# A change to a kernel

A Trainium2 kernel in raw Bass. Each change is traced through the code before it is run; then its result is given, and at the end why.

## The inputs

From the reference program:

~~~python
kernel_name = 'mk_vit_tower_cls_d1_tok_img512_r4_3752cc'
~~~

The reference program's inputs, by name, type and shape:

~~~text
x: float32 [64, 2, 104, 104]
cls_tok: float32 [1, 1, 128]
L0_tok_gamma: float32 [10, 104, 104]
L0_tok_beta: float32 [10, 104, 104]
L0_tok_W: float32 [128, 10, 8, 8]
L0_tok_b: float32 [128]
L0_attn_Wq: float32 [64, 128]
L0_attn_Wk: float32 [64, 128]
L0_attn_Wv: float32 [128, 128]
L0_attn_Wgk1: float32 [16, 128]
L0_attn_Wgk2: float32 [64, 16]
L0_attn_bgk2: float32 [64]
L0_attn_gnorm_w: float32 [32]
L0_attn_Wg: float32 [128, 128]
L0_attn_Wo: float32 [128, 128]
L0_ffn_router_w: float32 [128, 8]
L0_ffn_w1: float32 [8, 128, 512]
L0_ffn_b1: float32 [8, 512]
L0_ffn_w2: float32 [8, 512, 128]
L0_ffn_b2: float32 [8, 128]
L0_ffn_gamma: float32 [8, 128]
L0_ffn_beta: float32 [8, 128]
~~~

## The kernel

This version passes the check below. Parts that the changes do not touch are left out, as marked.

~~~python
from contextlib import ExitStack
import numpy as np
import concourse.bass as bass
from concourse import mybir
DT = mybir.dt
ALU = mybir.AluOpType
ACT = mybir.ActivationFunctionType
AX_X = mybir.AxisListType.X
F32, F16, BF16, I32, U32 = DT.float32, DT.float16, DT.bfloat16, DT.int32, DT.uint32
BATCH, CH, SIDE, PATCH, HALF = 64, 2, 104, 8, 4
GRID = SIDE // PATCH
HGRID = GRID + 1
ROWLEN = PATCH * SIDE
NSHIFT = 5
E_DIM = 128
TOK = GRID * GRID + 1
CHUNK = TOK // 2
NTOK = BATCH * TOK
GROUP = 8
NGROUP = BATCH // GROUP
MROWS, HROWS = GROUP * GRID, GROUP * HGRID
GTOK = GROUP * TOK
PAIRS = BATCH // 2
GPAIRS = GROUP // 2
PT = 2 * TOK
PTILES = -(-PT // 128)
PREST = PT - 128 * (PTILES - 1)
PCOLS = 128 * PTILES
NH, HK, HV = 4, 16, 32
NK = NH * HK
ROWS = 4
NEXP, FF = 8, 512
FC = FF // 128
YBUF = 8
PART_ROWS = NTOK // 128
SUM_ROWS = 5
NSUM = PART_ROWS // SUM_ROWS
SPACER = 256
XBUF = 8
SLOT = 256
REGION = NTOK + SLOT
NTILE = (2 * NTOK + NEXP * (SLOT - 1)) // SLOT
NTILE += NTILE % 2
XW = 130
# ... lines 45 to 48 left out
N_CONCAT = float(CH * NSHIFT * SIDE * SIDE)
EPS_TOK, EPS_LN, EPS_GN, EPS_FFN = 1e-7, 1e-5, 1e-5, 1e-6
# ... lines 51 to 59 stand in the diff
        at += n
    return cols, at
def const_array():
    cols, width = const_layout()
# ... lines 64 to 68 left out
    wt = np.array([1 if m in (0, HGRID - 1) else 2 for m in range(HGRID)] * GROUP, np.float32)
    img_h = np.repeat(np.arange(GROUP), HGRID)
    img_m = np.concatenate([np.repeat(np.arange(GROUP), GRID), np.full(HROWS - MROWS, -1)])
    for k, img in enumerate((img_h, img_m)):
# ... lines 73 to 103 left out
class Chain:
    def __init__(self, eng, sem):
        self.eng, self.sem, self.base, self.n = eng, sem, 0, 0
# ... lines 107 to 112 left out
    def step(self, ins):
        self.n += 1
        ins.then_inc(self.sem, 1)
    def settle(self):
        self.eng.wait_ge(self.sem, self.base + self.n)
        apart(self.eng)
# ... lines 119 to 121 left out
def build(nc, a, out_rows):
    cols, cwidth = const_layout()
    xs_dram = nc.dram_tensor("x_slots", (NEXP * REGION + SLOT, XW), F32, kind="Internal").ap()
    h1_dram = nc.dram_tensor("h1_rows", (NTOK, E_DIM), F32, kind="Internal").ap()
    y_dram = nc.dram_tensor("y_tokens", (2 * NTOK, E_DIM), F32, kind="Internal").ap()
    with ExitStack() as ctx:
# ... lines 128 to 131 left out
        cst = sb("cst", [128, cwidth])
# ... lines 133 to 135 left out
        ident = con("ident")
        eps = con("eps")
        h = sb("h", [128, PAIRS, PTILES, E_DIM])
        wt = sb("wt", [128, NSHIFT, E_DIM])
# ... lines 140 to 142 left out
        wproj = sb("wproj", [128, 6, E_DIM])
        nbgk = sb("nbgk", [128, 1])
        gnorm = sb("gnorm", [128, 1])
        rw = sb("rw", [128, NEXP])
# ... lines 147 to 150 left out
            def take(self, *shape, dt=F32):
                n = int(np.prod(shape))
                words = n if dt in (F32, I32, U32) else (n + 1) // 2
                v = self.home[:, self.at:self.at + words]
                self.at += words
                assert self.at <= self.end, self.at
                if dt is not F32:
                    v = v.bitcast(dt)
                if len(shape) > 1:
                    names = " ".join(f"d{i}" for i in range(len(shape)))
                    v = v.rearrange(f"p ({names}) -> p {names}", **{f"d{i}": s for i, s in enumerate(shape)})
                return v
# ... lines 163 to 165 left out
        xm = [A0.take(CH * ROWLEN) for _ in range(2)]
        xh = [A0.take(CH * ROWLEN) for _ in range(2)]
        xmn = [A0.take(GRID, CH * PATCH, PATCH) for _ in range(2)]
        xhn = [A0.take(HGRID, CH * PATCH, PATCH) for _ in range(2)]
        xe = A0.take(2, CH * PATCH, PATCH)
        sqj = A0.take(CH * ROWLEN, dt=BF16)
        gam_t = A0.take(NSHIFT, GRID, GRID)
        st = sb("st", [128, 24])
        h_words = PAIRS * PTILES * E_DIM
        AP_ = Arena(h[:, :, :, :].rearrange("p a c n -> p (a c n)"), GPAIRS * PTILES * E_DIM, h_words)
        wn = AP_.take(NSHIFT, CH * PATCH * PATCH)
        wn2 = AP_.take(6, E_DIM)
# ... lines 178 to 184 stand in the diff
        A1 = Arena()
        xn = A1.take(PTILES, E_DIM)
        xn_t = A1.take(PT)
        e_gk = A1.take(PT)
        e_dk, l_dk, cum, grow = (A1.take(TOK) for _ in range(4))
# ... lines 190 to 216 left out
        pad_i = A1.take(NEXP, dt=I32)
        pad_row = A1.take(2, XW)
# ... lines 219 to 222 left out
        A2.at = PHASE1_WORDS
# ... lines 224 to 227 left out
        at = A2.at
        A3 = Arena()
        A3.at = at - NEXP * FF
# ... lines 231 to 234 left out
        A3.at = at
        hid.append(A3.take(FC, SLOT))
        assert A3.at <= ARENA_WORDS - SPACER
        A3.at = 0
# ... lines 239 to 244 left out
        y_tok = [A3.take(SUM_ROWS, 2, E_DIM) for _ in range(YBUF)]
# ... lines 246 to 248 left out
        tile_tab = sb("tile_tab", [1, XBUF * NBLOCK], I32)
        expert_tab = sb("expert_tab", [1, NBLOCK, 2 * XBUF], I32)
# ... lines 251 to 257 stand in the diff
            "ln2_stats ln2_rstd xn2_ready xn2t_ps xn2t_sb lg_ps om_ready dif_ready edif_ready rk_ps "
            "slots_ready rank_used lg_ready max_ready best_ready pos_ready gate_done row_copied sc0 sc1 sc2 sc3 "
            "base_ready og_ready nb1_ready nb2_ready w1_loaded fw_loaded w1_upper w1_split "
            "cnt_ready cnt_ps tab_f_ready tab_ps pad_first pad_ready tab_ready pad_gone pad_stored xs0 "
            "xs1 xs2 xs3 xs4 xs5 xs6 xs7 norm_ready scl_ready gate_ready bns3_ready xt_ps xhi_ready xlo_ready "
# ... lines 263 to 269 stand in the diff
        SPARE[:] = [sem("passed")]
        block = ctx.enter_context(nc.Block())
        x_sl_loaded = [S[f"xs{n}"] for n in range(XBUF)]
# ... lines 273 to 279 stand in the diff
        RANKS = LOGITS + NEXP * PTILES
        def pairs(eng, chain, base, step):
            for p in range(PAIRS + LAST_LAG):
                def at(lag, work, *args):
                    q = p - lag
                    if 0 <= q < PAIRS:
# ... lines 286 to 291 left out
        def tiles(eng, chain, base, steps, step):
            experts, loads = [], []
            def iteration(i, u, n):
                if n == 0:
                    regs = [eng.alloc_register(name=f"expert_{len(loads)}_{r}") for r in range(2 * XBUF)]
# ... lines 297 to 315 left out
            for i in range(STEADY_TILES.stop, NTILE + LAST_TILE_LAG):
                chain.start(base)
# ... lines 318 to 323 stand in the diff
            for e in range(NEXP):
                sp.dma_start(w2_sb[:, e], a["L0_ffn_w2"][e].rearrange("(c f) n -> f c n", c=FC)).then_inc(S["fw_loaded"], 16)
            for dst, name in ((b2_all, "L0_ffn_b2"), (gam_all, "L0_ffn_gamma"), (bet_all, "L0_ffn_beta")):
                src = a[name].rearrange("(o e) n -> o e n", o=1).to_broadcast([128, NEXP, E_DIM])
                sp.dma_start(dst, src).then_inc(S["fw_loaded"], 16)
            sp.wait_ge(S["pad_ready"], 2)
# ... lines 330 to 332 left out
            with sp.Fori(0, PAIRS) as p:
                sp.wait_ge(S["h1_ready"], p + 1)
                full = 128 * (PTILES - 1)
                sp.dma_start(h1_dram[bass.ds(p * PT, full), :].rearrange("(c r) n -> r c n", r=128),
# ... lines 337 to 349 stand in the diff
                sp.wait_ge(sc, 32 * PTILES * PAIRS // ROWS)
            sp.wait_ge(S["pad_gone"], 16 * NEXP)
            def load(i, n):
                need(sp, S["y_ready"], i - XBUF + 1)
                r = sp.value_load(tile_tab[0:1, bass.ds(i, 1)], min_val=0, max_val=NEXP * REGION)
                sp.dma_start(x_sl[n], xs_dram[bass.ds(r, SLOT), :].rearrange("(s p) w -> p s w", s=2))\
                  .then_inc(x_sl_loaded[n], 16)
            for n in range(XBUF):
                load(n, n)
            sp.wait_ge(S["h1_stored"], 32 * PAIRS)
# ... lines 360 to 363 left out
            for i in range(NTILE // XBUF * XBUF, NTILE):
                load(i, i % XBUF)
            for gone in y_gone:
                sp.wait_ge(gone, 32 * (NTILE // 2))
            y_part = y_dram.rearrange("(p j k) n -> p j k n", p=128, k=2)
# ... lines 369 to 404 stand in the diff
                load_group(2 * k, 0)
                load_group(2 * k + 1, 1)
# ... lines 407 to 413 stand in the diff
                pool.dma_start(nbgk[NK * i:NK * i + NK, :], a["L0_attn_bgk2"].rearrange("(n o) -> n o", o=1))\
                    .then_inc(S["small_loaded"], 16)
            for hd in range(NH):
                pool.dma_start(gnorm[HV * hd:HV * hd + HV, :], a["L0_attn_gnorm_w"].rearrange("(n o) -> n o", o=1))\
                    .then_inc(S["small_loaded"], 16)
            for t in (gx[0][:, :, :, 0:1], gx[1][:, :, :, 0:1], gx_all[0][:, :, GTOK:], gx_all[1][:, :, GTOK:]):
                pool.memset(t, 0.0).then_inc(S["cleared"], 1)
            def after(name, pair, each=1, part=1):
                if pair < PAIRS:
                    pool.wait_ge(S[name], each * pair + part)
            def scatter(p, n):
# ... lines 425 to 427 left out
                for t in range(PTILES):
                    rows = 128 if t < PTILES - 1 else PREST
                    for k in range(2):
# ... lines 431 to 442 left out
                        pool.indirect_dma_start(
                            xs_dram, bass.IndirectOffsetOnAxis(ap=slot_i[n][0:rows, t, k:k + 1], axis=0),
                            row[n][0:rows, k, t, :], None).then_inc(scattered[n], 16)
            pool.wait_ge(S["base_ready"], 1)
            pool.memset(pad_row[:, :, 0:129], 0.0).then_inc(S["pad_ready"], 1)
            pool.memset(pad_row[:, :, 129:130], float(PAD_ID)).then_inc(S["pad_ready"], 1)
# ... lines 449 to 451 left out
            pool.wait_ge(S["pad_gone"], 16 * NEXP)
# ... lines 453 to 469 left out
            pool.wait_ge(S["tab_ready"], 1)
            tiles(pool, Chain(pool, None), 0, 0, tile_iteration)
# ... lines 472 to 513 stand in the diff
                if k == 0:
                    pe.wait_ge(S["xmn_done"], g + 1)
# ... lines 516 to 523 left out
            def y_tiles(g, par, k):
                if k == 0:
                    pe.wait_ge(S["tr_free"], 8 * g + 8)
                for j in range(2 * k, 2 * k + 2):
                    pair, t = j // PTILES, j % PTILES
                    q = GPAIRS * g + pair
                    if t == 0:
                        need(pe, S["h_added"], q - len(TOKEN_BANKS) + 1)
                        if q == 1:
                            pe.wait_ge(S["bt_ready"], 1)
# ... lines 534 to 539 left out
            def stats(g):
                pe.wait_ge(S["dsum_done"], g + 1)
                pe.wait_ge(S["asum_done"], g + 1)
                need(pe, S["var_done"], g)
                x0 = cols["stat_all"][0]
                x1 = cols["stat_edge"][0]
                for k in range(2):
                    o = ps[6][0:HROWS, 2 * k:2 * k + 2]
                    pe.matmul(o, cst[0:HROWS, x0 + k * HROWS:x0 + (k + 1) * HROWS], st[0:HROWS, 0:2], start=True, stop=False)
                    ins = pe.matmul(o, cst[0:HROWS, x1 + k * HROWS:x1 + (k + 1) * HROWS], st[0:HROWS, 2:4],
                                    start=False, stop=True)
                ins.then_inc(S["stat_ps"], 1)
            def group(g, par, tr=True, y=True, stat=True):
# ... lines 553 to 579 stand in the diff
                    ins = pe.transpose(ps[0][:, 128 * t:128 * t + 128], xn[:, t, :], ident)
                ins.then_inc(S["xnt_ps"], 1)
# ... lines 582 to 587 stand in the diff
                                        xn_t[:, TOK * i:TOK * i + TOK], start=True, stop=True, tile_position=(0, NK * i))
                ins.then_inc(S["qk_ps"], 1)
            def project_g(p, par):
                pe.wait_ge(S["xnt_sb"], p + 1)
                pe.matmul(ps[0][:, 0:PT], wproj[:, 3, :], xn_t, start=True, stop=True).then_inc(S["g_ps"], 1)
# ... lines 593 to 611 left out
            def keys(p, par):
                pe.wait_ge(S["qk_ready"], 3 * p + 3)
                need(pe, S["state_ready"], p)
                pe.transpose(ps[6][0:CHUNK, 0:128], kd[par][:, chunk(0)], ident).then_inc(S["kt_ps"], 1)
# ... lines 616 to 668 left out
            def ranks(p, par):
# ... lines 670 to 673 left out
                for t in range(PTILES):
                    rows = 128 if t < PTILES - 1 else PREST
# ... lines 676 to 680 left out
            def iteration(at):
# ... lines 682 to 691 left out
                at(2, attention_out)
# ... lines 693 to 704 stand in the diff
            copies = []
            def own(e):
                copies.append(pe.alloc_register(name=f"expert_copy_{len(copies)}"))
                pe.reg_mov(copies[-1], e)
                return bass.RuntimeValue.of_register_unchecked(copies[-1], min_val=0, max_val=NEXP - 1)
# ... lines 710 to 745 left out
            tiles(pe, Chain(pe, None), 0, 0, tile_iteration)
# ... lines 747 to 759 stand in the diff
                    for s in range(NSHIFT):
                        dst = (gam_t[:, s] if k == 0 else
                               bet_t[:, s, 1:TOK].rearrange("p (i j) -> p i j", i=GRID))[:, :, j0:j1]
                        ins = dve.tensor_copy(dst, src[:, s])
                        if ready and (half, s) == (1, NSHIFT - 1):
                            ins.then_inc(S[ready], 1)
                        else:
                            ch.step(ins)
# ... lines 768 to 791 stand in the diff
                dve.wait_ge(x_loaded[par], 16 * GROUP_DMAS * (u + 1))
                need(dve, S["xen_done"], g)
                need(dve, S["asum_done"], g)
                need(dve, S["stat_ps"], g)
                x3 = xh[par][0:HROWS, :].rearrange("r (cp w) -> r cp w", w=SIDE)
                ch.link(dve.tensor_copy(xe[0:HROWS, 0, :, HALF:PATCH], x3[:, :, 0:HALF]))
                dve.tensor_copy(xe[0:HROWS, 1, :, 0:HALF], x3[:, :, SIDE - HALF:SIDE]).then_inc(S["edge_done"], 1)
                dve.wait_ge(S["edge_done"], g + 1)
                dve.tensor_reduce(st[0:HROWS, 2:3], xe[0:HROWS].rearrange("r a b c -> r (a b c)"), AX_X, ALU.add)\
                   .then_inc(S["dsum_done"], 1)
            def stats_small(g):
                dve.wait_ge(S["stat_ps"], g + 1)
                m = st[0:HROWS, 4:8].rearrange("r (k a) -> r k a", k=2)
                ch.link(dve.tensor_scalar(st[0:HROWS, 4:8], ps[6][0:HROWS, 0:4], 1.0 / N_CONCAT, None, ALU.mult))
                ch.link(dve.tensor_tensor(st[0:HROWS, 8:10], m[:, :, 0], m[:, :, 0], ALU.mult))
                dve.tensor_tensor(st[0:HROWS, 10:12], m[:, :, 1], st[0:HROWS, 8:10], ALU.subtract).then_inc(S["var_done"], 1)
            def shifts(g):
                m = st[0:HROWS, 4:8].rearrange("r (k a) -> r k a", k=2)
                dve.wait_ge(S["rstd0_done"], g + 1)
                need(dve, S["xmn_done"], g)
                need(dve, S["xhn_done"], g)
                need(dve, S["xen_done"], g)
                dve.scalar_tensor_tensor(st[0:HROWS, 16:18], m[:, :, 0], -1.0, st[0:HROWS, 14:16],
                                         ALU.mult, ALU.mult).then_inc(S["nb_done"], 1)
# ... lines 816 to 820 left out
            def scale_fill(g, par, k):
# ... lines 822 to 824 left out
                def put(s, j0, j1, src):
                    dst = gx[par][:, s, :, 1:TOK].rearrange("p b (i j) -> p b i j", i=GRID)[:, :, :, j0:j1]
# ... lines 827 to 842 left out
            def tokens_out(g, k):
                dve.wait_ge(S["y_full"], GPAIRS * g + k + 1)
                src = ps[TOKEN_BANKS[(GPAIRS * g + k) % len(TOKEN_BANKS)]][:, 0:PCOLS].rearrange("p (t n) -> p t n", t=PTILES)
                hp = h[:, bass.ds(GPAIRS * g + k, 1), :, :].rearrange("p o t n -> p (o t) n")
                dve.tensor_tensor(hp, src, bt[:, :, :], ALU.add).then_inc(S["h_added"], 1)
            def ln1_stats(g, k):
                dve.wait_ge(S["h_added"], GPAIRS * g + k + 1)
# ... lines 850 to 859 left out
            def group(g, par, base, u, tr=True, y=True, stat=True):
                ch.start(base)
                for k in range(8):
                    if k == 1 and stat:
                        stats_sums(g + 1, 1 - par, u)
                    if k == 4 and stat:
                        stats_small(g + 1)
                    if k in (3, 4, 6, 7) and y:
                        tokens_out(g - 1, (3, 4, 6, 7).index(k))
                    if k == 5 and stat:
# ... lines 870 to 875 stand in the diff
                        ln1_stats(g - 1, (5, 7).index(k))
                    if k == 6 and stat:
                        normalise_edges(g + 1, 1 - par)
                if not tr:
                    for k in range(2, GPAIRS):
# ... lines 881 to 901 stand in the diff
            dbase += group(NGROUP, 0, dbase, NGROUP // 2, tr=False, stat=False)
# ... lines 903 to 908 stand in the diff
                for t in range(PTILES):
                    ch.step(dve.bn_stats(bns2[:, t], h[:, bass.ds(p, 1), t, :].rearrange("p o n -> p (o n)")))
                ch.settle()
# ... lines 912 to 916 left out
            def ln2_shift(p, par):
                dve.wait_ge(S["ln2_rstd"], p + 1)
                dve.scalar_tensor_tensor(nb2, mv2[:, :, 0], -1.0, rstd2, ALU.mult, ALU.mult).then_inc(S["nb2_ready"], 1)
            def scan(p, par):
                dve.wait_ge(S["l_ready"], p + 1)
                need(dve, S["e_ready"], 2 * p)
                dve.tensor_tensor_scan(cum, con("reset"), l_dk, 0.0, ALU.mult, ALU.add).then_inc(S["scan_done"], 1)
            def decayed(p, par):
# ... lines 925 to 927 left out
                for n in range(2):
                    dve.scalar_tensor_tensor(qd[par][:, n, :], ps[1][:, TOK:2 * TOK], con("eo")[:, n:n + 1], decay[par],
                                             ALU.mult, ALU.mult).then_inc(S["qk_ready"], 1)
                dve.tensor_tensor(kd[par], ps[1][:, 2 * TOK:3 * TOK], grow, ALU.mult).then_inc(S["qk_ready"], 1)
            def masked(p, par, n):
# ... lines 933 to 935 left out
                src = ps[2 + i][R, 0:PT].rearrange("p (c e t) -> p c e t", c=2, e=2)
                dst = att[R, 2 * duo:2 * duo + 2, 2 * i:2 * i + 2, :].rearrange("p e c t -> p c e t")
# ... lines 938 to 982 left out
            def one_hot(p, par):
                dve.wait_ge(S["best_ready"], p + 1)
                ch.link(dve.tensor_copy(ef[:], mi[:, :, 0:2]))
                x0, x1 = cols["expert"]
# ... lines 987 to 1034 left out
            ch.link(dve.tensor_copy(base[:, :], con("region")))
            ch.link(dve.memset(om[:, PTILES:PTILES + 1], 0.0))
            ch.link(dve.memset(o_f[:, PT:PCOLS], 0.0))
            dve.tensor_copy(ids[:, :], con("tokid")).then_inc(S["base_ready"], 1)
            dve.wait_ge(S["base_ready"], 1)
            ch.link(dve.tensor_copy(earlier_tok, con("before")))
# ... lines 1041 to 1043 left out
            dve.tensor_tensor(cnt[:, :], base[:, :], con("region"), ALU.subtract).then_inc(S["cnt_ready"], 1)
            dve.wait_ge(S["cnt_ps"], 1)
            ch.link(dve.tensor_copy(cnt_all, ps[0][:, 0:NEXP]))
            ch.link(dve.tensor_tensor(pad_f[0:1, :], cnt_all[0:1, :], con("region", 1), ALU.add))
            dve.tensor_copy(pad_i[0:1, :], pad_f[0:1, :]).then_inc(S["pad_first"], 1)
# ... lines 1049 to 1054 left out
            tile_no = con("slotid")[:, 0:1]
# ... lines 1056 to 1135 left out
            for c in range(NSUM):
                dve.wait_ge(y_loaded[c % YBUF], 16 * (c // YBUF) + 16)
                rows = h1_rows[:, SUM_ROWS * E_DIM * c:SUM_ROWS * E_DIM * (c + 1)].rearrange("p (j n) -> p j n", n=E_DIM)
                for k in range(2):
                    dve.tensor_tensor(rows, rows, y_tok[c % YBUF][:, :, k, :], ALU.add).then_inc(S["sum_ready"], 1)
                    dve.wait_ge(S["sum_ready"], 2 * c + k + 1)
# ... lines 1142 to 1158 stand in the diff
                act.wait_ge(x_loaded[par], 16 * GROUP_DMAS * (u + 1))
                need(act, S["stat_ps"], g)
                act.activation(sqj[0:HROWS, :], xh[par][0:HROWS, :], ACT.Square,
                               accum_out=st[0:HROWS, 1:2]).then_inc(S["ach"], 1)
                act.wait_ge(S["ach"], base + 1)
                act.activation(sqj[0:HROWS, :], xh[par][0:HROWS, :], ACT.Identity,
                               accum_out=st[0:HROWS, 0:1]).then_inc(S["ach"], 1)
                act.wait_ge(S["ach"], base + 2)
                act.wait_ge(S["edge_done"], g + 1)
                act.activation(sqj[0:HROWS, 0:256], xe[0:HROWS].rearrange("r a b c -> r (a b c)"), ACT.Square,
                               accum_out=st[0:HROWS, 3:4]).then_inc(S["asum_done"], 1)
            def rstd(g, base):
# ... lines 1171 to 1174 left out
                act.activation(st[0:HROWS, 12:14], st[0:HROWS, 10:12], ACT.Ln, bias=eps[0:HROWS, 0:1]).then_inc(S["ach"], 1)
                act.wait_ge(S["ach"], base + 3)
                act.activation(st[0:HROWS, 14:16], st[0:HROWS, 12:14], ACT.Exp, scale=-0.5).then_inc(S["rstd0_done"], 1)
            def normalise(g, par):
                act.wait_ge(S["nb_done"], g + 1)
                need(act, S["tr_full"], 8 * g - 12)
                act.activation(xmn[par][0:MROWS], xm[par][0:MROWS, :].rearrange("r (cp j q) -> r j cp q", j=GRID, q=PATCH),
                               ACT.Identity, bias=st[0:MROWS, 17:18], scale=st[0:MROWS, 15:16]).then_inc(S["xmn_done"], 1)
                need(act, S["tr_full"], 8 * g - 8)
                mid = xh[par][0:HROWS, :].rearrange("r (cp w) -> r cp w", w=SIDE)[:, :, HALF:SIDE - HALF]
                act.activation(xhn[par][0:HROWS, 1:GRID], mid.rearrange("r cp (n q) -> r n cp q", q=PATCH), ACT.Identity, bias=st[0:HROWS, 16:17],
                               scale=st[0:HROWS, 14:15]).then_inc(S["xhn_done"], 1)
            def group(g, par, u, stat=True):
                nu = u + par
                if stat:
                    stats_squares(g + 1, 1 - par, nu, 3 * (g + 1))
                    rstd(g + 1, 3 * (g + 1))
                    normalise(g + 1, 1 - par)
# ... lines 1193 to 1198 left out
            R = slice(0, CHUNK)
# ... lines 1200 to 1297 left out
            act.wait_ge(S["ln1_stats"], PAIRS)
            ach.start(3 * NGROUP)
            ach.link(act.activation(rs1, mv1[:, :, 1], ACT.Ln, bias=eps[:, 1:2]))
# ... lines 1301 to 1306 stand in the diff
                m = n % 2
                act.wait_ge(S["xt_ps"], i + 1)
                need(act, S["h_ps"], 4 * (i - 1))
                act.activation(x_hi[m], ps[m][:, 0:SLOT], ACT.Copy).then_inc(S["xhi_ready"], 1)
# ... lines 1311 to 1330 left out
            for c in range(NSUM):
                act.wait_ge(S["sum_ready"], 2 * c + 2)
                part = slice(SUM_ROWS * E_DIM * c, SUM_ROWS * E_DIM * (c + 1))
# ... lines 1334 to 1356 left out
~~~

## The check

Each version is built for the chip and then run in the instruction-level simulator with its race detector on. The run must end, and the outputs must be finite and agree with the reference within bounds. A version can fail by a data race, a semaphore race, a deadlock, NaN or inf, wrong values, a read of memory that it has not written, or a refusal by the build. The simulator fills memory that was never written with NaN and refuses most reads of bytes that still belong to an earlier tile.

## Change 1, to the kernel above

~~~diff
--- before.py
+++ after.py
@@ -51,9 +51,9 @@
 def const_layout():
     cols, at = {}, 0
     for name, n in (
-        ("ident", 128), ("stat_all", 2 * HROWS), ("stat_edge", 2 * HROWS), ("causal", CHUNK),
+        ("ident", 128), ("stat_all", 2 * HROWS), ("stat_edge", 2 * HROWS), ("eps", 8), ("causal", CHUNK),
         ("eo", 2), ("meanv", 128), ("before", 128), ("reset", TOK),
-        ("cls_sel", PCOLS), ("expert", 8), ("region", 8), ("eps", 8), ("tokid", PTILES), ("slotid", 2),
+        ("cls_sel", PCOLS), ("expert", 8), ("region", 8), ("tokid", PTILES), ("slotid", 2),
         ("tiles_k", 43), ("one_row", 128),
     ):
         cols[name] = (at, at + n)
@@ -178,7 +178,7 @@
         wgk1 = AP_.take(E_DIM)
         wgk2t = AP_.take(E_DIM)
         bc = AP_.take(E_DIM)
-        bet_t = AP_.take(NSHIFT, PCOLS)
+        bet_t, bt_t = AP_.take(NSHIFT, TOK), AP_.take(PCOLS)
         gb = [AP_.take(CH * ROWLEN) for _ in range(2)]
         b1_n = AP_.take(128)
         gbp = [AP_.take(GRID, CH * PATCH, PATCH) for _ in range(2)]
@@ -251,7 +251,7 @@
         b1_t = sb("b1_t", [128, NEXP * FC])
         ps = [ctx.enter_context(nc.psum_tensor(f"ps{i}", [128, 512], F32)) for i in range(8)]
         names = (
-            "c_loaded cleared wn_loaded gam_loaded bet_loaded w_loaded small_loaded xl0 xl1 edge_done dsum_done asum_done "
+            "c_loaded c_rest cleared wn_loaded gam_loaded bet_loaded w_loaded small_loaded xl0 xl1 edge_done dsum_done asum_done "
             "stat_ps var_done h_out h1_stored h1_loaded ln1_stats ln1_rstd xn_ready xnt_ps xnt_sb qk_ps carry_ps g_ps v_ps "
             "l_ready scan_done e_ready g_copied g_ready v_ready qk_ready sc_ps att_ready kt_ps kt_ready "
             "st_ps state_ready o_ps sq_ready ms_ps lms_ready u_ready fac_ready o_ready ao_ps h1_ready "
@@ -263,7 +263,7 @@
             "h_ps h_ready w2_ps xb_ready t_ready rstd3_stats rstd3_ready y_ready yg0 yg1 yl0 yl1 yl2 yl3 "
             "yl4 yl5 yl6 yl7 sum_ready rstd0_done nb_done xmn_done xhn_done tr_full tr_free y_full "
             "spaced h_added dch ach xen_done wn_ps wt_ready gam_flat gam_ps gam_ready bet_flat bet_ps bet_ready "
-            "w_ps gk2_ready gk_ps w_ready bt_ps bt_ready "
+            "w_ps gk2_ready gk_ps w_ready bt_ps bt_copied bt_turned bt_ready "
         ).split()
         S = {n: sem(n) for n in names}
         x_loaded = [S["xl0"], S["xl1"]]
@@ -273,7 +273,7 @@
         scattered = [S[f"sc{n}"] for n in range(ROWS)]
         y_gone = [S["yg0"], S["yg1"]]
         TOKEN_BANKS = (4, 5, 7)
-        CLEAR_ST, CLEAR_XH0, CLEAR_XE, CLEAR_XH1, CLEAR_BET, CLEAR_ALL = 1, 2, 3, 4, 5, 9
+        CLEAR_ST, CLEAR_XH0, CLEAR_XE, CLEAR_XH1, CLEAR_BET, CLEAR_ALL = 1, 2, 3, 4, 6, 10
         y_loaded = [S[f"yl{n}"] for n in range(YBUF)]
         LAST_LAG = 5
         LOGITS = PCOLS
@@ -318,6 +318,14 @@
                 iteration(i, i // XBUF, i % XBUF)
                 base += chain.n
             return base
+        def pad_experts(eng, experts):
+            eng.wait_ge(S["pad_first"], 1)
+            regs = [eng.alloc_register(name=f"pad_first_{e}") for e in experts]
+            eng.load(regs, pad_i[0:1, experts[0]:experts[-1] + 1])
+            for r in regs:
+                first = bass.RuntimeValue.of_register_unchecked(r, min_val=0, max_val=NEXP * REGION - SLOT)
+                eng.dma_start(xs_dram[bass.ds(first, SLOT), :].rearrange("(p s) w -> p (s w)", s=2),
+                              pad_row.rearrange("p s w -> p (s w)")).then_inc(S["pad_gone"], 16)
         def expert_sync(sp):
             sp.wait_ge(S["y_full"], PAIRS)
             sp.dma_start(w1_raw, a["L0_ffn_w1"].rearrange("e d f -> d e f")).then_inc(S["w1_loaded"], 16)
@@ -337,13 +345,7 @@
                              h[:, bass.ds(p, 1), 0:PTILES - 1, :].rearrange("p o c n -> p (o c) n")).then_inc(S["h1_stored"], 16)
                 sp.dma_start(h1_dram[bass.ds(p * PT + full, PREST), :],
                              h[0:PREST, bass.ds(p, 1), PTILES - 1, :].rearrange("p o n -> p (o n)")).then_inc(S["h1_stored"], 16)
-            sp.wait_ge(S["pad_first"], 1)
-            regs = [sp.alloc_register(name=f"pad_first_{e}") for e in range(NEXP)]
-            sp.load(regs, pad_i[0:1, :])
-            for r in regs:
-                first = bass.RuntimeValue.of_register_unchecked(r, min_val=0, max_val=NEXP * REGION - SLOT)
-                sp.dma_start(xs_dram[bass.ds(first, SLOT), :].rearrange("(s p) w -> p s w", s=2), pad_row)\
-                  .then_inc(S["pad_gone"], 16)
+            pad_experts(sp, range(0, NEXP // 2))
             sp.wait_ge(S["tab_ready"], 1)
             sp.wait_ge(S["w1_split"], NEXP)
             for sc in scattered:
@@ -369,36 +371,50 @@
             for c in range(NSUM):
                 need(sp, S["sum_ready"], 2 * (c - YBUF + 1))
                 sp.dma_start(y_tok[c % YBUF], y_part[:, SUM_ROWS * c:SUM_ROWS * c + SUM_ROWS]).then_inc(y_loaded[c % YBUF], 16)
+        def half_rows(eng, g, par, b):
+            img = a["x"][bass.ds(g * GROUP + b, 1)]
+            eng.dma_start(xh[par][HGRID * b + 1:HGRID * b + GRID, :].rearrange("m (c r) -> m c r", c=CH),
+                          img[:, :, HALF:SIDE - HALF, :].rearrange("o c (m p) w -> (o m) c (p w)", p=PATCH))\
+               .then_inc(x_loaded[par], 16)
+        def edge_rows(eng, g, par):
+            edge = HALF * SIDE
+            imgs = a["x"][bass.ds(g * GROUP, GROUP)]
+            for m, r0, at in ((0, 0, edge), (HGRID - 1, SIDE - HALF, 0)):
+                eng.dma_start(
+                    xh[par][m:m + (GROUP - 1) * HGRID + 1:HGRID, :].rearrange("b (c r) -> b c r", c=CH)[:, :, at:at + edge],
+                    imgs[:, :, r0:r0 + HALF, :].rearrange("b c p w -> b c (p w)"),
+                ).then_inc(x_loaded[par], 16)
         @block.sync
         def _(sp):
-            sp.dma_start(cst[:], a["consts"]).then_inc(S["c_loaded"], 16)
-            sp.dma_start(wn[:, :, :], a["L0_tok_W"].rearrange("e (s c) p q -> e s (c p q)", c=CH)).then_inc(S["wn_loaded"], 16)
+            part = cols["causal"][0]
+            sp.dma_start(cst[:, 0:part], a["consts"][:, 0:part]).then_inc(S["c_loaded"], 16)
+            def main_rows(g, par, b):
+                img = a["x"][bass.ds(g * GROUP + b, 1)]
+                sp.dma_start(xm[par][GRID * b:GRID * b + GRID, :].rearrange("i (c r) -> i c r", c=CH),
+                             img.rearrange("o c (i p) w -> (o i) c (p w)", p=PATCH)).then_inc(x_loaded[par], 16)
+            sp.wait_ge(S["cleared"], CLEAR_XH0)
+            for b in range(GROUP):
+                main_rows(0, 0, b)
             for s in range(NSHIFT):
                 sp.dma_start(gb[0][GRID * s:GRID * s + GRID, :].rearrange("i (c r) -> i c r", c=CH),
                              a["L0_tok_gamma"][CH * s:CH * s + CH].rearrange("c (i p) w -> i c (p w)", p=PATCH))\
                   .then_inc(S["gam_loaded"], 16)
+            sp.dma_start(wn[:, :, :], a["L0_tok_W"].rearrange("e (s c) p q -> e s (c p q)", c=CH)).then_inc(S["wn_loaded"], 16)
+            for dst, src in (
+                (bc[0:1, :], a["L0_tok_b"].rearrange("(o n) -> o n", o=1)), (bc[1:2, :], a["cls_tok"][0]),
+                (wn2[0:NK, 0, :], a["L0_attn_Wq"]), (wn2[0:NK, 1, :], a["L0_attn_Wk"]), (wgk1[0:16, :], a["L0_attn_Wgk1"]),
+                (wn2[:, 3, :], a["L0_attn_Wg"]), (wn2[:, 4, :], a["L0_attn_Wv"]), (wn2[:, 5, :], a["L0_attn_Wo"]),
+                (rw[:, :], a["L0_ffn_router_w"]), (b1_n[0:NEXP * FC, :], a["L0_ffn_b1"].rearrange("e (c f) -> (e c) f", c=FC)),
+            ):
+                sp.dma_start(dst, src).then_inc(S["w_loaded"], 16)
+            sp.dma_start(cst[:, part:], a["consts"][:, part:]).then_inc(S["c_rest"], 16)
             def load_group(g, par):
                 need(sp, S["xmn_done"], g - 1)
                 need(sp, S["xhn_done"], g - 1)
                 for b in range(GROUP):
-                    img = a["x"][bass.ds(g * GROUP + b, 1)]
-                    sp.dma_start(
-                        xm[par][GRID * b:GRID * b + GRID, :].rearrange("i (c r) -> i c r", c=CH),
-                        img.rearrange("o c (i p) w -> (o i) c (p w)", p=PATCH),
-                    ).then_inc(x_loaded[par], 16)
-                    sp.dma_start(
-                        xh[par][HGRID * b + 1:HGRID * b + GRID, :].rearrange("m (c r) -> m c r", c=CH),
-                        img[:, :, HALF:SIDE - HALF, :].rearrange("o c (m p) w -> (o m) c (p w)", p=PATCH),
-                    ).then_inc(x_loaded[par], 16)
-                edge = HALF * SIDE
-                imgs = a["x"][bass.ds(g * GROUP, GROUP)]
-                for m, r0, at in ((0, 0, edge), (HGRID - 1, SIDE - HALF, 0)):
-                    sp.dma_start(
-                        xh[par][m:m + (GROUP - 1) * HGRID + 1:HGRID, :].rearrange("b (c r) -> b c r", c=CH)[:, :, at:at + edge],
-                        imgs[:, :, r0:r0 + HALF, :].rearrange("b c p w -> b c (p w)"),
-                    ).then_inc(x_loaded[par], 16)
-            sp.wait_ge(S["cleared"], CLEAR_XH0)
-            load_group(0, 0)
+                    main_rows(g, par, b)
+                    half_rows(sp, g, par, (b + GROUP // 2) % GROUP)
+                edge_rows(sp, g, par)
             sp.wait_ge(S["cleared"], CLEAR_XH1)
             load_group(1, 1)
             with sp.Fori(1, NGROUP // 2) as k:
@@ -407,7 +423,7 @@
             expert_sync(sp)
         @block.gpsimd
         def _(pool):
-            for t in (st[:, :], xh[0], xe, xh[1], bet_t):
+            for t in (st[:, :], xh[0], xe, xh[1], bet_t, bt_t):
                 pool.memset(t, 0.0).then_inc(S["cleared"], 1)
             pool.dma_start(wn2[0:NK, 2, 0:16], a["L0_attn_Wgk2"]).then_inc(S["small_loaded"], 16)
             for i in range(2):
@@ -472,42 +488,44 @@
         @block.tensor
         def _(pe):
             pe.wait_ge(S["c_loaded"], 16)
-            pe.wait_ge(S["wn_loaded"], 16)
-            for s in range(NSHIFT):
-                ins = pe.transpose(ps[s // 4][:, 128 * (s % 4):128 * (s % 4) + 128], wn[:, s, :], ident)
-            ins.then_inc(S["wn_ps"], 1)
             def patch_transposes(k, flat, done):
                 pe.wait_ge(S[flat], 1)
                 for j in range(GRID):
                     ins = pe.transpose(ps[2 + 2 * k + j // 7][:, 65 * (j % 7):65 * (j % 7) + 65],
                                        gbp[k][0:65, j].rearrange("r a b -> r (a b)"), ident[0:65, 0:65])
                 ins.then_inc(S[done], 1)
+            def token_weights():
+                pe.wait_ge(S["wn_loaded"], 16)
+                for s in range(NSHIFT):
+                    ins = pe.transpose(ps[s // 4][:, 128 * (s % 4):128 * (s % 4) + 128], wn[:, s, :], ident)
+                ins.then_inc(S["wn_ps"], 1)
             def weight_transposes():
                 pe.wait_ge(S["w_loaded"], 16 * N_WLOADS)
                 pe.wait_ge(S["small_loaded"], 16 * N_SMALL)
-                for n, (w, rows) in enumerate(((0, NK), (1, NK), (3, 128), (4, 128))):
-                    pe.transpose(ps[7][:, 128 * n:128 * n + rows], wn2[0:rows, w, :], ident[0:rows, 0:rows])
-                pe.transpose(ps[1][:, 128:256], wn2[:, 5, :], ident)
-                pe.transpose(ps[1][:, 256:256 + NEXP * FC], b1_n[0:NEXP * FC, :], ident[0:NEXP * FC, 0:NEXP * FC])
-                pe.transpose(ps[1][0:16, 320:320 + NK], wn2[0:NK, 2, 0:16], ident[0:NK, 0:NK]).then_inc(S["w_ps"], 1)
+                pe.transpose(ps[5][:, 454:454 + NEXP * FC], b1_n[0:NEXP * FC, :], ident[0:NEXP * FC, 0:NEXP * FC])
+                pe.transpose(ps[5][0:16, 390:390 + NK], wn2[0:NK, 2, 0:16], ident[0:NK, 0:NK])
+                at = 0
+                for w, rows in ((0, NK), (1, NK), (3, 128), (4, 128), (5, 128)):
+                    ins = pe.transpose(ps[7][:, at:at + rows], wn2[0:rows, w, :], ident[0:rows, 0:rows])
+                    at += rows
+                ins.then_inc(S["w_ps"], 1)
             def decay_weights():
                 pe.wait_ge(S["gk2_ready"], 1)
+                pe.matmul(ps[4][:, 256:256 + NK], wgk1[0:16, :], wgk2t[0:16, 0:NK], start=True, stop=True).then_inc(S["gk_ps"], 1)
+            def beta_products():
+                pe.wait_ge(S["c_rest"], 16)
                 pe.wait_ge(S["wt_ready"], 2)
-                pe.matmul(ps[0][:, 0:NK], wgk1[0:16, :], wgk2t[0:16, 0:NK], start=True, stop=True).then_inc(S["gk_ps"], 1)
-            def beta_tokens(t):
-                if t == 0:
-                    pe.wait_ge(S["wt_ready"], 2)
-                    pe.wait_ge(S["bet_ready"], 1)
-                o = ps[5][:, 128 * t:128 * t + 128]
+                pe.wait_ge(S["bet_ready"], 1)
+                o = ps[4][:, 0:TOK]
                 for s in range(NSHIFT):
-                    pe.matmul(o, bet_t[:, s, 128 * t:128 * t + 128], wt[:, s, :], start=s == 0, stop=False)
+                    pe.matmul(o, wt[:, s, :], bet_t[:, s, :], start=s == 0, stop=False)
                 x0, _y = cols["cls_sel"]
-                ins = pe.matmul(o, cst[0:2, x0 + 128 * t:x0 + 128 * t + 128], bc[0:2, :], start=False, stop=True)
-                if t == PTILES - 1:
-                    ins.then_inc(S["bt_ps"], 1)
-            patch_transposes(0, "gam_flat", "gam_ps")
-            patch_transposes(1, "bet_flat", "bet_ps")
-            weight_transposes()
+                pe.matmul(o, bc[0:2, :], cst[0:2, x0:x0 + TOK], start=False, stop=True).then_inc(S["bt_ps"], 1)
+            def beta_turn():
+                pe.wait_ge(S["bt_copied"], 2)
+                for t in range(PTILES):
+                    ins = pe.transpose(ps[5][:, 128 * t:128 * t + 128], bt_t[:, 128 * t:128 * t + 128], ident)
+                ins.then_inc(S["bt_turned"], 1)
             fills = [[[(xmn[par][0:MROWS, j], MROWS) for j in range(*f)] for f in MAIN_FILLS] +
                      [[(xhn[par][0:HROWS, n], HROWS) for n in range(*f)] for f in HALF_FILLS] for par in range(2)]
             def transpose_fill(g, par, k):
@@ -553,27 +571,35 @@
                 for k in range(8):
                     if tr:
                         transpose_fill(g, par, k)
+                    if (g, k) == (1, 0):
+                        beta_turn()
                     if k == 3 and stat:
                         stats(g + 1)
                     if 1 <= k <= GPAIRS * PTILES // 2 and y:
                         y_tiles(g - 1, 1 - par, k - 1)
+            patch_transposes(0, "gam_flat", "gam_ps")
             stats(0)
+            token_weights()
+            patch_transposes(1, "bet_flat", "bet_ps")
+            weight_transposes()
+            pe.wait_ge(S["wt_ready"], 2)
+            pe.wait_ge(S["gam_ready"], 1)
+            group(0, 0, y=False)
             decay_weights()
-            beta_tokens(0)
-            pe.wait_ge(S["gam_ready"], 1)
-            pe.wait_ge(S["w_ready"], 1)
-            group(0, 0, y=False)
-            for t in range(1, PTILES):
-                beta_tokens(t)
+            beta_products()
             group(1, 1)
             group(2, 0)
             for g in range(3, NGROUP - 1):
                 group(g, g % 2)
             group(NGROUP - 1, 1, stat=False)
             group(NGROUP, 0, tr=False, stat=False)
+            def keep_clock(bank):
+                pe.matmul(ps[bank][:, 0:PCOLS], ident, cst[:, 0:PCOLS], start=True, stop=True)
             def chunk(c):
                 return slice(CHUNK * c, CHUNK * c + CHUNK)
             def front_transpose(p, par):
+                if p < 4:
+                    keep_clock(7)
                 pe.wait_ge(S["xn_ready"], PTILES * p + PTILES)
                 need(pe, S["v_ready"], p)
                 for t in range(PTILES):
@@ -582,6 +608,8 @@
             def project_decays(p, par):
                 pe.wait_ge(S["xnt_sb"], p + 1)
                 need(pe, S["qk_ready"], 3 * p)
+                if 1 <= p < 7:
+                    keep_clock(1)
                 for n, w in enumerate((2, 0, 1)):
                     for i in range(2):
                         ins = pe.matmul(ps[1][NK * i:NK * i + NK, TOK * n:TOK * n + TOK], wproj[:, w, 0:NK],
@@ -693,12 +721,16 @@
                 at(1, outputs)
                 at(3, route_transpose)
                 at(0, keys)
+            for _ in range(7):
+                keep_clock(2)
             pairs(pe, Chain(pe, None), 0, iteration)
             pe.wait_ge(S["cnt_ready"], 1)
             pe.matmul(ps[0][:, 0:NEXP], con("one_row", 1), cnt[0:1, :], start=True, stop=True).then_inc(S["cnt_ps"], 1)
             pe.wait_ge(S["tab_f_ready"], 1)
             pe.transpose(ps[1][0:1, 0:128], tab_f[:, 0:1], ident)
             pe.transpose(ps[1][0:1, 128:256], tab_f[:, 1:2], ident).then_inc(S["tab_ps"], 1)
+            for _ in range(8):
+                keep_clock(0)
             pe.wait_ge(S["tab_ready"], 1)
             pe.wait_ge(S["w1_split"], NEXP)
             pe.wait_ge(S["fw_loaded"], 16 * (NEXP + 3))
@@ -747,13 +779,14 @@
         @block.vector
         def _(dve):
             ch = Chain(dve, S["dch"])
-            dve.wait_ge(S["wn_ps"], 1)
-            dve.tensor_copy(wt[:, 0:4, :], ps[0][:, :].rearrange("p (s n) -> p s n", s=4)).then_inc(S["wt_ready"], 1)
-            dve.tensor_copy(wt[:, 4, :], ps[1][:, 0:128]).then_inc(S["wt_ready"], 1)
-            for k, (loaded, flat) in enumerate((("gam_loaded", "gam_flat"), ("bet_loaded", "bet_flat"))):
+            def patches_flat(k, loaded, flat):
                 dve.wait_ge(S[loaded], 16 * NSHIFT)
                 dve.tensor_copy(gbp[k][0:65], gb[k][0:65, :].rearrange(
                     "r (cp j q) -> r j cp q", j=GRID, q=PATCH)).then_inc(S[flat], 1)
+            def token_weights_out():
+                dve.wait_ge(S["wn_ps"], 1)
+                dve.tensor_copy(wt[:, 0:4, :], ps[0][:, :].rearrange("p (s n) -> p s n", s=4)).then_inc(S["wt_ready"], 1)
+                dve.tensor_copy(wt[:, 4, :], ps[1][:, 0:128]).then_inc(S["wt_ready"], 1)
             def patches_out(k, ready):
                 for half, (j0, j1) in enumerate(((0, 7), (7, 13))):
                     src = ps[2 + 2 * k + half][:, 0:65 * (j1 - j0)].rearrange("p (j s i) -> p s i j", s=NSHIFT, i=GRID)
@@ -768,24 +801,25 @@
             def beta_out():
                 dve.wait_ge(S["cleared"], CLEAR_BET)
                 dve.wait_ge(S["bet_ps"], 1)
-                patches_out(1, None)
-                ch.settle()
-                dve.tensor_copy(bet_t[:, :, TOK:PT], bet_t[:, :, 0:TOK]).then_inc(S["bet_ready"], 1)
+                patches_out(1, "bet_ready")
             def weights_out():
                 dve.wait_ge(S["w_ps"], 1)
                 dve.wait_ge(S["small_loaded"], 16 * N_SMALL)
-                dve.tensor_copy(wgk2t[0:16, 0:NK], ps[1][0:16, 320:320 + NK]).then_inc(S["gk2_ready"], 1)
-                ch.step(dve.tensor_copy(b1_t[:, :], ps[1][:, 256:256 + NEXP * FC]))
+                ch.step(dve.tensor_copy(b1_t[:, :], ps[5][:, 454:454 + NEXP * FC]))
+                dve.tensor_copy(wgk2t[0:16, 0:NK], ps[5][0:16, 390:390 + NK]).then_inc(S["gk2_ready"], 1)
                 ch.step(dve.tensor_scalar(wproj[:, 0, 0:NK], ps[7][:, 0:NK], HK ** -0.5, None, ALU.mult))
-                ch.step(dve.tensor_copy(wproj[:, 1, 0:NK], ps[7][:, 128:128 + NK]))
-                ch.step(dve.tensor_copy(wproj[:, 3:5, :], ps[7][:, 256:512].rearrange("p (a n) -> p a n", a=2)))
-                ch.step(dve.tensor_scalar(wproj[:, 5, :], ps[1][:, 128:256], gnorm[:, 0:1], None, ALU.mult))
+                ch.step(dve.tensor_copy(wproj[:, 1, 0:NK], ps[7][:, NK:2 * NK]))
+                ch.step(dve.tensor_copy(wproj[:, 3:5, :], ps[7][:, 128:384].rearrange("p (a n) -> p a n", a=2)))
+                ch.step(dve.tensor_scalar(wproj[:, 5, :], ps[7][:, 384:512], gnorm[:, 0:1], None, ALU.mult))
                 ch.step(dve.tensor_scalar(nbgk[:, :], nbgk[:, :], -1.0, None, ALU.mult))
-            def decay_weights_out():
+            def beta_products_out():
                 dve.wait_ge(S["gk_ps"], 1)
-                dve.tensor_copy(wproj[:, 2, 0:NK], ps[0][:, 0:NK]).then_inc(S["w_ready"], 1)
+                dve.wait_ge(S["bt_ps"], 1)
+                dve.tensor_copy(wproj[:, 2, 0:NK], ps[4][:, 256:256 + NK]).then_inc(S["w_ready"], 1)
+                for i in range(2):
+                    dve.tensor_copy(bt_t[:, TOK * i:TOK * i + TOK], ps[4][:, 0:TOK]).then_inc(S["bt_copied"], 1)
             def beta_tokens_out():
-                dve.wait_ge(S["bt_ps"], 1)
+                dve.wait_ge(S["bt_turned"], 1)
                 dve.tensor_copy(bt[:, :, :], ps[5][:, 0:PCOLS].rearrange("p (a n) -> p a n", a=PTILES)).then_inc(S["bt_ready"], 1)
                 dve.wait_ge(S["bt_ready"], 1)
             def stats_sums(g, par, u):
@@ -870,6 +904,14 @@
                         shifts(g + 1)
                     if tr:
                         scale_fill(g, par, k)
+                    if (g, k) == (0, 2):
+                        beta_out()
+                    if (g, k) == (0, 4):
+                        weights_out()
+                    if (g, k) == (0, 7):
+                        beta_products_out()
+                    if (g, k) == (1, 0):
+                        beta_tokens_out()
                     if k in (0, 1) and g >= 2:
                         ln1_stats(g - 2, k + 2)
                     if k in (5, 7) and y:
@@ -881,21 +923,20 @@
                         ln1_stats(g - 1, k)
                 return ch.n
             ch.start(0)
+            dve.wait_ge(S["cleared"], CLEAR_XE)
+            stats_sums(0, 0, 0)
+            patches_flat(0, "gam_loaded", "gam_flat")
+            patches_flat(1, "bet_loaded", "bet_flat")
+            stats_small(0)
+            shifts(0)
             dve.wait_ge(S["gam_ps"], 1)
             patches_out(0, "gam_ready")
-            dve.wait_ge(S["cleared"], CLEAR_XE)
-            stats_sums(0, 0, 0)
-            beta_out()
-            weights_out()
-            stats_small(0)
-            shifts(0)
             normalise_edges(0, 0)
-            decay_weights_out()
+            token_weights_out()
             dve.wait_ge(S["gam_ready"], 1)
             dve.wait_ge(S["cleared"], CLEAR_ALL)
             dbase = ch.n
             dbase += group(0, 0, dbase, 0, y=False)
-            beta_tokens_out()
             for g in range(1, NGROUP - 1):
                 dbase += group(g, g % 2, dbase, (g + 1) // 2)
             dbase += group(NGROUP - 1, 1, dbase, NGROUP // 2, stat=False)
@@ -903,6 +944,7 @@
             dve.wait_ge(S["ln1_rstd"], 1)
             dve.scalar_tensor_tensor(nb1[:, :], mv1[:, :, 0], -1.0, rstd1[:, :], ALU.mult, ALU.mult).then_inc(S["nb1_ready"], 1)
             R = slice(0, CHUNK)
+            dve.wait_ge(S["c_rest"], 16)
             def ln2_stats(p, par):
                 dve.wait_ge(S["h1_ready"], p + 1)
                 apart(dve)
@@ -1142,17 +1184,14 @@
         @block.scalar
         def _(act):
             act.preload_act_table_set("natural_log_exp_and_others")
+            act.wait_ge(S["cleared"], CLEAR_XH0)
+            for b in range(GROUP):
+                half_rows(act, 0, 0, (b + GROUP // 2) % GROUP)
+            edge_rows(act, 0, 0)
             for s in range(NSHIFT):
                 act.dma_start(gb[1][GRID * s:GRID * s + GRID, :].rearrange("i (c r) -> i c r", c=CH),
                               a["L0_tok_beta"][CH * s:CH * s + CH].rearrange("c (i p) w -> i c (p w)", p=PATCH))\
                    .then_inc(S["bet_loaded"], 16)
-            for dst, src in (
-                (bc[0:1, :], a["L0_tok_b"].rearrange("(o n) -> o n", o=1)), (bc[1:2, :], a["cls_tok"][0]),
-                (wn2[0:NK, 0, :], a["L0_attn_Wq"]), (wn2[0:NK, 1, :], a["L0_attn_Wk"]), (wgk1[0:16, :], a["L0_attn_Wgk1"]),
-                (wn2[:, 3, :], a["L0_attn_Wg"]), (wn2[:, 4, :], a["L0_attn_Wv"]), (wn2[:, 5, :], a["L0_attn_Wo"]),
-                (rw[:, :], a["L0_ffn_router_w"]), (b1_n[0:NEXP * FC, :], a["L0_ffn_b1"].rearrange("e (c f) -> (e c) f", c=FC)),
-            ):
-                act.dma_start(dst, src).then_inc(S["w_loaded"], 16)
             act.wait_ge(S["c_loaded"], 16)
             act.wait_ge(S["cleared"], CLEAR_ST)
             def stats_squares(g, par, u, base):
@@ -1301,6 +1340,8 @@
             act.activation(rstd1[:, :], rs1, ACT.Exp, scale=-0.5).then_inc(S["ln1_rstd"], 1)
             act.wait_ge(S["nb1_ready"], 1)
             abase = pairs(act, ach, 3 * NGROUP + ach.n, iteration)
+            act.wait_ge(S["pad_ready"], 2)
+            pad_experts(act, range(NEXP // 2, NEXP))
             act.wait_ge(S["tab_ready"], 1)
             act.wait_ge(S["w1_split"], NEXP)
             def upper_half(i, n, u, e):
~~~

### Trace

1. Hunks in order.
- `eps` moves ahead of `causal`. `bet_t` shrinks to 5 x TOK, and `bt_t` [PCOLS] is added.
- Semaphores `c_rest`, `bt_copied` and `bt_turned` are added. CLEAR_BET becomes 6 and CLEAR_ALL 10.
- `pad_experts` splits the pad DMAs between SP and ACT.
- Constants load in two parts. Group 0 loads split between SP (`xm`) and ACT (`xh`). Weight loads move to SP.
- Pool clears `bt_t` as well.
- PE reorders its set-up: weight transposes go to banks 5 and 7, decay and beta products to bank 4, and `beta_turn` to bank 5. `keep_clock` writes banks 7, 1, 2 and 0.
- DVE reorders the matching copies and runs several of them inside groups 0 and 1. It gains a `c_rest` wait.
- ACT issues loads and four pad DMAs.

2. Constants. HROWS = 112, so `part` = 128 + 224 + 224 + 8 = 584. `ident`, both stat matrices and `eps` lie below it. `keep_clock` reads `cst[:, 0:384]`, also below 584. `cls_sel` is read by `beta_products` after `pe.wait_ge(S["c_rest"], 16)`, and DVE waits for `c_rest` before pair work. Any Pool read of a constant is in omitted lines.

3. Clears. Order is st 1, xh0 2, xe 3, xh1 4, bet_t 5, bt_t 6, then four more to 10. Every constant matches. TOK = 170, PT = 340, PCOLS = 384. `bt_t` gets columns 0:170 and 170:340; columns 340:384 stay zero from the memset.

4. Group 0 loads. `x_loaded[0]` receives 8 from `main_rows`, 8 from `half_rows` and 2 from edges, times 16. Both issuers wait for CLEAR_XH0. Could group 2's increments meet group 0's wait? `load_group(2, 0)` needs `xmn_done` >= 1, which follows both waiters through `nb_done`. Closed.

5. Beta mathematics. `pe.matmul(o, wt[:, s, :], bet_t[:, s, :], ...)` gives [128 embedding, 170 token]. The class term has K = 2, giving the same shape. Three transposes with `ident` restore token rows. Operands are in SBUF and the output is one bank.
Is `bet_ready` enough without the old settle? It is attached to the last of ten DVE copies, and the Trainium skill's TensorE page calls the DVE queue strict FIFO, while its PSUM page fires engine-attached updates on completion. The old settle preceded a DVE read of `bet_t` that is gone.

6. Set-up banks. Beta patches use bank 4 columns 0:455 and bank 5 columns 0:390. Weight transposes use bank 5 columns 390:454 and 454:486, disjoint bytes. PE writes them with no wait on the DVE read of beta patches; the bank is shared, but the bytes are not. The DVE read follows stats, shifts and two scale fills, so simultaneous use is unlikely, though not excluded by a semaphore.
Bank 4 columns 256:320 are overwritten after `gk2_ready`, which DVE raises at (0,4), after `beta_out` at (0,2). Columns 0:170 wait for `bet_ready`. `beta_turn` waits for `bt_copied` 2, which DVE issues after `weights_out`, so the old contents of banks 5 and 7 are read. Token pair 0 uses bank 4 after that same wait; pair 1 uses bank 5 after `bt_ready`.

7. Deadlock. PE finishes group 0 before `decay_weights`; DVE waits for `gk_ps` and `bt_ps` only at (0,7), after `scale_fill(0, par, 7)`. PE's `stats(1)` at k = 3 needs sums DVE makes at k = 1. At (1,0) PE fills, then turns; DVE empties that fill, then waits for `bt_turned`. No cycle appears. Chain counts inside group 0 are included in the returned `ch.n`.

8. Pad DMAs. Four experts on each queue give 8 x 16 on `pad_gone`, as the waits expect. `(p s)` gives 128 partitions of 2 rows of 130, equal in size to `pad_row`. ACT waits for `pad_ready` 2 and `pad_first`, which only need the pair work to end. Closed.

9. `keep_clock(2)`, seven times after `group(NGROUP, ...)`. Are earlier bank 2 fills read? `y_tiles(7, ...)` waits for `tr_free` >= 64, all fills of all groups. Closed. `keep_clock(1)` covers columns 0:384 inside the 510 columns the following matmuls overwrite, behind the same `qk_ready` wait. `keep_clock(0)` follows `tab_f_ready`, after DVE's `cnt_all` copy.

10. `keep_clock(7)` in `front_transpose`, p = 0, stands before `pe.wait_ge(S["xn_ready"], ...)`. Who last reads bank 7? TOKEN_BANKS = (4, 5, 7). In group 8, y pairs are q = 28 (28 % 3 = 1, bank 5), 29 (2, bank 7), 30 (0, bank 4), 31 (1, bank 5). Their waits are `h_added` >= q - 2: 26, 27, 28, 29. The last value, 29, proves the reads of pairs 0 to 28 only. DVE's read for q = 29 is `tensor_tensor(hp, src, bt...)` on `ps[7][:, 0:384]`, and its completion raises `h_added` to 30.

11. Does anything else carry that completion to PE before the write? The `tr_free` 64 wait is taken before the q = 28 tiles. The bank 2 matmuls wait for nothing. In the first trip, stages with lag 1 or more are skipped by `if 0 <= q < PAIRS`; the other lag-0 stages printed wait for products of `front_transpose`. Its `xn_ready` wait would cover pair 29, but comes after `keep_clock(7)`. The matmul writes the same 384 columns on all 128 partitions. The seven bank 2 matmuls delay it, but the Trainium skill's PSUM page asks for a semaphore guard, and delay is not one. Omitted lines of `y_tiles` and `pairs` could hold a wait; none is printed.

12. For p = 1 to 3, `xn_ready` of p = 0 has been met, so the token reads are over. Bank 7's pair-stage users are omitted.

13. Ranking. The first fault is the unordered write-after-read on bank 7 between DVE's pair 29 read and PE's first `keep_clock(7)`; it is a missing edge on every schedule, though usual timing hides it. The bank 5 sharing of step 6 is weaker, since bytes differ. Values would probably be right, so the forecast is a reported data race.

Verdict before the run: it fails with a data race (chance of passing: 30 in 100).

### Result

The version failed with a data race.

~~~text
PsumBankConflict: PSUM bank conflict (core 0): PE WRITE(ps7) and the earlier DVE READ(ps7) both use PSUM bank 7, partitions 0-31, and nothing orders them: the earlier instruction is DVE instruction #457 and engine PE is only synchronized with DVE instructions through #456.
Prior Instruction I-10280 : DVE TensorTensor wait:S[y_full]>=30 out=[dt.float32@h_set+11136:[[12288, 128], [1, 384]]] in=[dt.float32@ps7_set:[[512, 128], [1, 384]], dt.float32@bt_set:[[384, 128], [1, 384]]] op=AluOpType.add  update:S[h_added]++1
Current Instruction I-3568 :  PE Matmult out=[dt.float32@ps7_set:[[512, 128], [1, 384]]] in=[dt.float32@cst_set:[[1673, 128], [1, 384]], dt.float32@cst_set:[[1673, 128], [1, 128]]] start_tensor_calc=True stop_tensor_calc=True tile_size=(128, 128) tile_position=(0, 0) 
~~~

## Trying a fix

Steps 10 and 11 found this fault: DVE #457, with `y_full` >= 30 and `h_added`++, is pair 29's read of `ps7`; PE, synchronized through #456, writes it in `keep_clock(7)`. One `h_added` wait for PAIRS, after the bank 2 matmuls, supplies the edge.

~~~diff
--- before.py
+++ after.py
@@ -724,4 +724,5 @@
             for _ in range(7):
                 keep_clock(2)
+            pe.wait_ge(S["h_added"], PAIRS)
             pairs(pe, Chain(pe, None), 0, iteration)
             pe.wait_ge(S["cnt_ready"], 1)
~~~

`h_added` reaches 32 only after every token read, pair 29's included, so `keep_clock(7)` follows them. PE has already issued every matmul that those reads need, so the wait brings no cycle, and no later increment can race it. The bank 2 matmuls stay in front of it. The remaining risk is a reader of bank 7 in left-out pair stages that meets `keep_clock(7)` at p = 1 to 3, or another fault hidden later in the run. Chance of passing: 82 in 100.

The patched version passed the check.

The run confirms that one `h_added` wait before `pairs` closes the reported conflict, and no other fault showed; the patched version was not run on a chip. It cures the fault and keeps all the clock matmuls. The count is a little wider than bank 7 needs: 30 would cover pair 29, and 32 also gives up overlap of the first `keep_clock(7)` with the reads of pairs 30 and 31.

## Why change 1 failed

The rule that decides the case is on the Trainium skill's PSUM page: guard PSUM by bank and quadrant with a semaphore. The wait that releases one bank to PE says nothing about a later read of another. Before the change, `front_transpose` began with `pe.wait_ge(S["xn_ready"], ...)`, and no printed line of the pair work wrote bank 7 ahead of it.

The chip is exposed too: overlap there raises a collision with wrong read data, and an earlier write would replace pair 29's sums. No run shows how often timing would let it happen.

The trace in hindsight. The forecast before the run was right. The doubt in step 11 about an unprinted wait in `y_tiles` or `pairs` is settled: none ordered the two instructions. Steps 10 and 11 had rested partly on those left-out lines.

Step 6 miscounts the bank 5 case. `beta_out` at (0, 2) comes after `scale_fill(0, par, k)` for k = 0, 1 and 2, so three scale fills precede it, not two. Those fills empty transposes that PE issues after `weight_transposes`, and matmuls complete in order, so a wait on them would order the bank 5 writes before DVE's read. That wait is in left-out lines, so the claim that no semaphore excludes overlap was not supported; the patched version keeps these lines and drew no report. Step 13 is right that the bytes differ, but wrong to call the sharing weaker for that: the message and the PSUM page go by bank and partitions, not by bytes.

To carry over. When a matmul is added ahead of an existing wait, find the last access of its PSUM bank and quadrants by each other engine, and check that a wait that PE has already passed orders that access before the matmul.
